# A change to a kernel

A Trainium2 kernel in raw Bass. Each change is traced through the code before it is run; then its result is given, and at the end why.

## The inputs

From the reference program:

~~~python
kernel_name = 'mk_gnn_preln_d4_gnn_r8_034a32'
~~~

The reference program's inputs, by name, type and shape:

~~~text
x: float32 [6250, 128]
src: int32 [100000]
dst: int32 [100000]
edge_attr_64: float32 [100000, 64]
edge_weight: float32 [100000]
edge_weight1: float32 [100000, 1]
L0_gnn_Wf1: float32 [1, 64]
L0_gnn_bf1: float32 [64]
L0_gnn_Wf2: float32 [64, 64]
L0_gnn_bf2: float32 [64]
L0_gnn_Wi1: float32 [128, 128]
L0_gnn_bi1: float32 [128]
L0_gnn_Wi2: float32 [128, 128]
L0_gnn_bi2: float32 [128]
L0_gnn_gamma: float32 [128]
L0_gnn_beta: float32 [128]
L0_gnn_mov_mean: float32 [128]
L0_gnn_mov_var: float32 [128]
L1_gnn_W: float32 [2, 128, 128]
L1_gnn_att_src: float32 [2, 128]
L1_gnn_att_dst: float32 [2, 128]
L1_gnn_bias: float32 [2, 128]
L1_gnn_gamma: float32 [2, 128]
L1_gnn_beta: float32 [2, 128]
L2_gnn_global_state: float32 [64]
L2_gnn_Wm1: float32 [128, 256]
L2_gnn_bm1: float32 [128]
L2_gnn_Wm2: float32 [128, 128]
L2_gnn_bm2: float32 [128]
L2_gnn_Wu1: float32 [128, 320]
L2_gnn_bu1: float32 [128]
L2_gnn_Wu2: float32 [128, 128]
L2_gnn_bu2: float32 [128]
L2_gnn_ln_g: float32 [128]
L2_gnn_ln_b: float32 [128]
L3_gnn_W: float32 [128, 128]
L3_gnn_att_src: float32 [8, 16]
L3_gnn_att_dst: float32 [8, 16]
L3_gnn_bias: float32 [128]
~~~

## The kernel

This version passes the check below. Parts that the changes do not touch are left out, as marked.

~~~python
from contextlib import ExitStack, contextmanager
import concourse.bass as bass
from concourse import mybir
F32 = mybir.dt.float32
I32 = mybir.dt.int32
ALU = mybir.AluOpType
ACT = mybir.ActivationFunctionType
AX = mybir.AxisListType
P = 128
N = 6250
E = 100000
D = 128
EA = 64
NF = 64
NODE_TILES = -(-N // P)
GN = 4
NG = -(-NODE_TILES // GN)
NBP = GN * NG
FULL = N // P
REST = N - FULL * P
EP, EC = 125, 800
G = 8
MAX_TILES = (E + NODE_TILES * (P - 1)) // P
NT = -(-MAX_TILES // (2 * G)) * 2 * G
ITERS = NT // (2 * G)
SLOTS = NT * P
NTP = NT + G
SC = 16
RW = 72
R_DLOC, R_SRC, R_POS, R_W, R_SLOC = 64, 65, 66, 67, 68
AW = D + 8
MW = 132
SKIP = 1 << 20
LN_EPS = 1e-5
BN_EPS = 1e-3
CUTOFF = 8.0
SLOPE = 0.2
PI = 3.141592653589793
class Steps:
    def __init__(self, eng, sem, start=0):
        self.eng, self.sem, self.start, self.n = eng, sem, start, 0
    def then(self, ins):
        ins.then_inc(self.sem, 1)
        self.n += 1
        self.eng.wait_ge(self.sem, self.start + self.n)
def later(i):
    return not (isinstance(i, int) and i == 0)
def looped(eng, n, body):
    body(0, True)
    with eng.Fori(1, n) as i:
        body(i, False)
def gnn(nc, a, out, stop=4):
    ctx = ExitStack()
    names = [0]
    def sem(name):
        names[0] += 1
        return nc.alloc_semaphore(name=f"{name}_{names[0]}")
    @contextmanager
    def stage_of_work():
        before = nc.snapshot_sems()
        yield
        nc.clear_and_free_semaphores(nc.allocated_since(before))
        nc.all_engine_barrier()
    def dram(name, shape, dt=F32):
        return nc.dram_tensor(name, shape, dt, kind="Internal").ap()
    def sbuf(stack, name, shape, dt=F32):
        names[0] += 1
        return stack.enter_context(nc.sbuf_tensor(f"{name}_{names[0]}", shape, dt))
# ... lines 69 to 71 left out
    with ctx:
        def sb(name, shape, dt=F32):
            return sbuf(ctx, name, shape, dt)
        bank = [ctx.enter_context(nc.psum_tensor(f"bank{i}", [P, 512], F32)) for i in range(8)]
# ... lines 76 to 81 left out
        acc_of_d = sb("acc_of_d", [1, NTP], I32)
        acc_of_s = sb("acc_of_s", [1, NTP], I32)
        X = sb("X", [P, NBP, D])
        ACC = sb("ACC", [P, NBP, AW])
# ... lines 86 to 107 left out
        with ExitStack() as tmp:
# ... lines 109 to 140 left out
            with stage_of_work():
# ... lines 142 to 148 left out
                NW = len(vec) + len(mat) + 7
                with nc.Block() as block:
                    @block.sync
                    def _(sp):
                        sp.dma_start(node[0][:, :], a["dst"].rearrange("(p c) -> p c", c=EC)).then_inc(edges_in, 16)
                        sp.dma_start(node[1][:, :], a["src"].rearrange("(p c) -> p c", c=EC)).then_inc(edges_in, 16)
                        sp.dma_start(wt[:, :], a["edge_weight"].rearrange("(p c) -> p c", c=EC)).then_inc(edges_in, 16)
                        sp.dma_start(wf1[:, :], a["L0_gnn_Wf1"].to_broadcast([P, NF])).then_inc(edges_in, 16)
                        sp.dma_start(bf1[:, :], a["L0_gnn_bf1"].unsqueeze(0).to_broadcast([P, NF])).then_inc(edges_in, 16)
                        sp.dma_start(bf2[:, :], a["L0_gnn_bf2"].unsqueeze(0).to_broadcast([P, NF])).then_inc(edges_in, 16)
                        sp.dma_start(wf2[:, :, :], a["L0_gnn_Wf2"].unsqueeze(0).to_broadcast([P, NF, NF])).then_inc(edges_in, 16)
                        for t, v in vec.values():
                            sp.dma_start(t[:, :], v.unsqueeze(0).to_broadcast([P, D])).then_inc(weights_in, 16)
                        for t, v in mat.values():
                            sp.dma_start(t[:, :], v).then_inc(weights_in, 16)
                        for t, v in ((bi1_col, a["L0_gnn_bi1"]), (bu1_col, a["L2_gnn_bu1"]), (gs_col, a["L2_gnn_global_state"])):
                            sp.dma_start(t[:, :], v.rearrange("(p a) -> p a", a=1)).then_inc(weights_in, 16)
                        for t, v in ((wm1, "L2_gnn_Wm1"), (wm2, "L2_gnn_Wm2"), (wu1, "L2_gnn_Wu1"), (wu2, "L2_gnn_Wu2")):
                            sp.dma_start(t[:, :], a[v]).then_inc(weights_in, 16)
                        sp.wait_ge(x_zero, 1)
                        sp.dma_start(X[:, 0:FULL, :], a["x"][0:FULL * P, :].rearrange("(b p) f -> p b f", p=P)).then_inc(filled, 16)
                        sp.dma_start(X[0:REST, FULL, :], a["x"][FULL * P:N, :]).then_inc(filled, 16)
                        sp.wait_ge(pads, 1)
                        sp.dma_start(rec_d.rearrange("(k p j) w -> p k (j w)", p=P, j=G),
                                     pad_rec[:, :].unsqueeze(1).to_broadcast([P, NT // G, G * RW])).then_inc(filled, 16)
                        sp.dma_start(msg_d.rearrange("(k p j) w -> p k (j w)", p=P, j=G),
                                     pad_msg[:, :].unsqueeze(1).to_broadcast([P, NT // G, G * MW])).then_inc(filled, 16)
                        sp.wait_ge(filled, 64)
# ... lines 177 to 206 left out
                    def _(pe):
                        pe.wait_ge(consts, 1)
                        pe.wait_ge(counts_ready, 1)
                        for q in range(2):
                            nc.tensor.matmul(bank[q][:, 0:NODE_TILES], tri[0:EP, :], count[q][:, :], start=True, stop=True)
                            nc.tensor.matmul(bank[2 + q][:, 0:NODE_TILES], ones[0:EP, :], count[q][:, :], start=True,
                                             stop=True).then_inc(offs_in_psum, 1)
                        pe.wait_ge(weights_in, 16 * NW)
                        for n, (w, lo, hi) in enumerate(((wm1, 0, 128), (wm1, 128, 192), (wm1, 192, 256), (wm2, 0, 128))):
                            nc.tensor.transpose(bank[4][0:hi - lo, n * P:n * P + P], w[:, lo:hi], ident[:, :]).then_inc(wT_ready, 1)
                        for n, (w, lo, hi) in enumerate(((wu1, 0, 128), (wu1, 128, 256), (wu1, 256, 320), (wu2, 0, 128))):
                            nc.tensor.transpose(bank[5][0:hi - lo, n * P:n * P + P], w[:, lo:hi], ident[:, :]).then_inc(wT_ready, 1)
                        pe.wait_ge(wT_copied, 1)
                        nc.tensor.matmul(bank[6][:, 0:P], gs_b[:, :], wmcT[:, :], start=True, stop=True)
                        nc.tensor.matmul(bank[7][:, 0:1], wucT[:, :], gs_col[:, :], start=True, stop=True).then_inc(cvec_ready, 1)
                    @block.scalar
                    def _(act):
                        st = Steps(act, steps_a)
                        act.wait_ge(filt_ready, 1)
                        for f in range(NF):
                            if f >= 2:
                                act.wait_ge(tanh_used, f - 1)
                            nc.scalar.activation(th[f % 2][:, :], wt[:, :], ACT.Tanh, bias=fbias[0:EP, f:f + 1],
                                                 scale=fscale[0:EP, f:f + 1]).then_inc(tanh_ready, 1)
                        act.wait_ge(tanh_used, NF)
                        act.wait_ge(cos_ready, 1)
                        st.then(nc.scalar.activation(th[0][:, :], th[1][:, :], ACT.Sin, bias=half_pi[0:EP, :],
                                                     scale=-PI / CUTOFF))
                        act.sem_inc(cos_ready, 1)
                        act.wait_ge(wT_ready, 8)
                        for n, (t, r) in enumerate(((wmaT, P), (wmbT, 64), (wmcT, 64), (wm2T, P))):
                            st.then(nc.scalar.copy(t[:, :], bank[4][0:r, n * P:n * P + P]))
                        for n, (t, r) in enumerate(((wuaT, P), (wubT, P), (wucT, 64), (wu2T, P))):
                            st.then(nc.scalar.copy(t[:, :], bank[5][0:r, n * P:n * P + P]))
                        st.then(nc.scalar.copy(gs_b[:, :], gs_col[:, 0:1].to_broadcast([64, D])))
                        act.sem_inc(wT_copied, 1)
                        act.wait_ge(bnv, 1)
                        st.then(nc.scalar.activation(bn_scale[:, :], bn_scale[:, :], ACT.Sqrt, bias=zero1[:, :]))
                        act.sem_inc(bns, 1)
# ... lines 246 to 335 left out
            with stage_of_work():
# ... lines 337 to 341 left out
                with nc.Block() as block:
                    @block.sync
                    def _(sp):
                        def body(i, first):
                            for h in range(2):
                                if first:
                                    sp.wait_ge(cleared, h + 1)
                                else:
                                    sp.wait_ge(scattered[h], i * (16 * SC))
                                sp.dma_start(rec[h][:, :, 0:EA],
                                             attr_v[:, bass.ds((2 * i + h) * SC, SC), :]).then_inc(attr_in[h], 16)
                        looped(sp, EC // (2 * SC), body)
                    @block.vector
                    def _(dve):
                        def body(i, first):
                            for h in range(2):
                                if first:
                                    nc.vector.memset(rec[h][:, :, EA:RW], 0.0).then_inc(cleared, 1)
                                    dve.wait_ge(cleared, h + 1)
                                else:
                                    dve.wait_ge(scattered[h], i * (16 * SC))
                                nc.vector.tensor_copy(rec[h][:, :, EA:EA + 5], meta[:, bass.ds((2 * i + h) * SC, SC), :]) \
                                    .then_inc(meta_in[h], 1)
                                nc.vector.tensor_copy(ixs[h][:, :], row[0][:, bass.ds((2 * i + h) * SC, SC)]) \
                                    .then_inc(meta_in[h], 1)
                        looped(dve, EC // (2 * SC), body)
                    @block.gpsimd
                    def _(pool):
                        with pool.Fori(0, EC // (2 * SC)) as i:
                            for h in range(2):
                                pool.wait_ge(attr_in[h], i * 16 + 16)
                                pool.sem_inc(tick, 1)
                                pool.wait_ge(meta_in[h], i * 2 + 2)
                                pool.sem_inc(tick, 1)
                                for j in range(SC):
                                    pool.indirect_dma_start(rec_d, bass.IndirectOffsetOnAxis(ap=ixs[h][:, j:j + 1], axis=0),
                                                            rec[h][:, j, :], None).then_inc(scattered[h], 16)
                        for h in range(2):
                            pool.wait_ge(scattered[h], 16 * SC * (EC // (2 * SC)))
        H = sb("H", [P, NBP, AW])
        XI = sb("XI", [P, NBP, D])
        Y = sb("Y", [P, NBP, D])
        def per_tile(t, w=D):
            return t.unsqueeze(2).to_broadcast([P, NBP, w])
        def per_col(t):
            return t[:, :].unsqueeze(1).to_broadcast([P, NBP, D])
# ... lines 388 to 394 left out
                    def _(dve):
                        self.dve, self.st, self.asked, self.done = dve, Steps(dve, steps), asked, done
                        work(self, nc.vector, self.st.then)
                    @block.scalar
                    def _(act):
                        for n, (o, i, f) in enumerate(self.jobs):
                            act.wait_ge(asked, n + 1)
                            nc.scalar.activation(o, i, f, bias=zero1[0:P, :]).then_inc(done, 1)
# ... lines 403 to 421 left out
        def node_product(dst, srcs, ws, w2=None, hidden=None, bias=None):
# ... lines 423 to 426 left out
            with nc.Block() as block:
                @block.vector
                def _(dve):
                    with dve.Fori(0, NG) as g:
                        for n, s in enumerate(srcs):
                            nc.vector.tensor_copy(stage[n][:, :, :], s[:, bass.ds(g * GN, GN), 0:D]).then_inc(staged, 1)
                        if w2 is not None and hidden == "softplus":
                            dve.wait_ge(in_hid, g * 3 + 1)
                            nc.vector.tensor_scalar(hid[:, :], bank[2][:, :], bias[:, 0:1], None, ALU.add).then_inc(steps, 1)
                            dve.wait_ge(steps, g * 4 + 1)
                            nc.vector.tensor_scalar(tmp_e[:, :], hid[:, :], -1.0, None, ALU.mult).then_inc(steps, 1)
                            dve.wait_ge(steps, g * 4 + 2)
                            nc.vector.tensor_tensor(tmp_e[:, :], tmp_e[:, :], hid[:, :], ALU.min).then_inc(steps, 1)
                            dve.wait_ge(steps, g * 4 + 3)
                            dve.sem_inc(in_hid, 1)
                            dve.wait_ge(in_hid, g * 3 + 3)
                            nc.vector.scalar_tensor_tensor(hid[:, :], hid[:, :], 0.0, tmp_e[:, :], ALU.max, ALU.add) \
                                .then_inc(steps, 1)
                            dve.wait_ge(steps, g * 4 + 4)
                            dve.sem_inc(hid_ready, 1)
                        dve.wait_ge(prod, g + 1)
                        nc.vector.tensor_copy(dst[:, bass.ds(g * GN, GN), 0:D],
                                              bank[3][:, :].rearrange("p (j f) -> p j f", f=D)).then_inc(hsteps, 1)
                        dve.wait_ge(hsteps, g + 1)
                @block.tensor
                def _(pe):
                    with pe.Fori(0, NG) as g:
                        for n in range(k):
                            pe.wait_ge(staged, g * k + n + 1)
                            for j in range(GN):
                                ins = nc.tensor.transpose(bank[n][:, j * P:j * P + P], stage[n][:, j, :], ident[:, :])
                            ins.then_inc(turned, 1)
                        pe.wait_ge(turned_sb, g * k + k)
                        if w2 is None:
                            for j in range(GN):
                                for n in range(k):
                                    ins = nc.tensor.matmul(bank[3][:, j * P:j * P + P], stT[n][:, j * P:j * P + P],
                                                           ws[n][:, :], start=(n == 0), stop=(n == k - 1))
                        else:
                            for n in range(k):
                                ins = nc.tensor.matmul(bank[2][:, :], ws[n][:, :], stT[n][:, :], start=(n == 0), stop=(n == k - 1))
                            ins.then_inc(in_hid, 1)
                            pe.wait_ge(hid_ready, g + 1)
                            for j in range(GN):
                                ins = nc.tensor.matmul(bank[3][:, j * P:j * P + P], hid[:, j * P:j * P + P], w2[:, :],
                                                       start=True, stop=True)
                        ins.then_inc(prod, 1)
                @block.scalar
                def _(act):
                    with act.Fori(0, NG) as g:
                        for n in range(k):
                            act.wait_ge(turned, g * k + n + 1)
                            nc.scalar.copy(stT[n][:, :], bank[n][:, :]).then_inc(turned_sb, 1)
                        if w2 is not None and hidden == "relu":
                            act.wait_ge(in_hid, g + 1)
                            nc.scalar.activation(hid[:, :], bank[2][:, :], ACT.Relu, bias=bias[:, 0:1]).then_inc(hid_ready, 1)
                        if w2 is not None and hidden == "softplus":
                            act.wait_ge(in_hid, g * 3 + 2)
                            nc.scalar.activation(tmp_e[:, :], tmp_e[:, :], ACT.Exp, bias=zero1[:, :]).then_inc(turned_sp, 1)
                            act.wait_ge(turned_sp, g + 1)
                            nc.scalar.activation(tmp_e[:, :], tmp_e[:, :], ACT.Ln, bias=one1[:, :]).then_inc(in_hid, 1)
        one1 = sb("one1", [P, 1])
        turned_sp = sem("exp_done")
        Yflat = Y[:, :, :].rearrange("p b f -> p (b f)")
        oh = [Yflat[:, h * G * P:(h + 1) * G * P].rearrange("p (j n) -> p j n", j=G) for h in range(2)]
        ohT = [Yflat[:, (2 + h) * G * P:(3 + h) * G * P] for h in range(2)]
        rows = [sb(f"rows{h}", [P, G, D + 8]) for h in range(2)]
        msgs = [Yflat[:, 4 * G * P + h * G * AW:4 * G * P + (h + 1) * G * AW].rearrange("p (j w) -> p j w", j=G)
                for h in range(2)]
        recs = [sb(f"recs{h}", [P, G, RW]) for h in range(2)]
        ixr = [sb(f"ixr{h}", [P, G], I32) for h in range(2)]
        z = [sb(f"z{h}", [P, G, 8]) for h in range(2)]
        adc = sb("adc", [P, NBP * 16])
        def onehot(dve, h, loc):
            return nc.vector.tensor_tensor(oh[h][:, :, :], iota_row[:, :].unsqueeze(1).to_broadcast([P, G, P]),
                                           loc.to_broadcast([P, G, P]), ALU.is_equal)
        sums = [ACC[:, :, :].rearrange("p b w -> p (b w)"), H[:, :, :].rearrange("p b w -> p (b w)")]
        def both_sums(v, then, w):
            then(v.tensor_tensor(ACC[:, :, 0:w], ACC[:, :, 0:w], H[:, :, 0:w], ALU.add))
        def node_tiles(engine, tiles, i, h):
            return nc.values_load_multi_w_load_instructions(
                tiles[0:1, bass.ds(i * 2 * G + h * G, G)], engines=[engine], min_val=0,
                max_val=(NODE_TILES - 1) * (AW if tiles is not tile_of_d else 1),
                skip_runtime_bounds_check_because="setup cuts them at NODE_TILES - 1")[1]
        def sum_slot(j):
            return bank[4 + j // 3][:, (j % 3) * 136:(j % 3) * 136 + 136]
        def add_sums(dve, i, h, tiles, w, summed, added):
            at = node_tiles(mybir.EngineType.DVE, tiles, i, h)
            dve.wait_ge(summed, i * 2 + h + 1)
            for j in range(G):
                t = i * 2 * G + h * G + j
                acc = sums[j % 2][:, bass.ds(at[j], w)]
                if j >= 2 or h or later(i):
                    dve.wait_ge(added, t - 1)
                nc.vector.tensor_tensor(acc, acc, sum_slot(j)[:, 0:w], ALU.add).then_inc(added, 1)
        def ahead(h):
            return (1, 0) if h == 0 else (0, 1)
        def turn_onehot(pe, i, h, oh_ready, turned, ohT_ready):
            pe.wait_ge(oh_ready[h], i + 1)
            if later(i) or h:
                pe.wait_ge(ohT_ready, i * 4 + 2 * h)
            for j in range(G):
                ins = nc.tensor.transpose(bank[j // 4][:, (j % 4) * P:(j % 4) * P + P], oh[h][:, j, :], ident[:, :])
                if j % 4 == 3:
                    ins.then_inc(turned, 1)
        def copy_turned(act, i, h, turned, ohT_ready, ohT_used):
            if later(i):
                act.wait_ge(ohT_used[h], i)
            for n in range(2):
                act.wait_ge(turned, i * 4 + 2 * h + n + 1)
                nc.scalar.copy(ohT[h][:, n * 512:n * 512 + 512], bank[n][:, :]).then_inc(ohT_ready, 1)
        def layer0_dst_pass():
            rec_in, oh_ready, ohT_used, scaled, sent, kept = ([sem(f"{n}{h}") for h in range(2)] for n in
                                                              ("rec_in", "oh_ready", "ohT_used", "scaled", "sent", "kept"))
            turned, ohT_ready, picked, psum_free = sem("turned"), sem("ohT_ready"), sem("picked"), sem("psum_free")
            cleared = sem("cleared")
            fields = XI[:, :, :].rearrange("p b f -> p (b f)")[:, 0:NT * 5].rearrange("p (t k) -> p t k", k=5)
            rec_v = rec_d.rearrange("(k p j) w -> k p (j w)", p=P, j=G)
            with nc.Block() as block:
                @block.sync
                def _(sp):
                    def body(i, first):
                        for h in range(2):
                            if not first:
                                sp.wait_ge(kept[h], i)
                            sp.dma_start(recs[h][:, :, :].rearrange("p j w -> p (j w)"),
                                         rec_v[bass.ds(2 * i + h, 1)].rearrange("k p w -> (k p) w")).then_inc(rec_in[h], 16)
                    looped(sp, ITERS, body)
                @block.vector
                def _(dve):
                    def prepare(i, h):
                        t = i * 2 * G + h * G
                        dve.wait_ge(rec_in[h], i * 16 + 16)
                        nc.vector.tensor_copy(fields[:, bass.ds(t, G), :], recs[h][:, :, EA:EA + 5]).then_inc(kept[h], 1)
                        dve.wait_ge(kept[h], i + 1)
                        if later(i):
                            dve.wait_ge(ohT_used[h], i)
                        onehot(dve, h, fields[:, bass.ds(t, G), 0:1]).then_inc(oh_ready[h], 1)
                    def finish(i, h):
                        t = i * 2 * G + h * G
                        if later(i):
                            dve.wait_ge(sent[h], i * (16 * G))
                        nc.vector.tensor_copy(rows[h][:, :, D:D + 1], fields[:, bass.ds(t, G), R_SLOC - EA:R_SLOC - EA + 1]) \
# ... lines 570 to 579 left out
                        dve.wait_ge(scaled[h], i * 4 + 4)
                        dve.sem_inc(psum_free, 1)
                    for h in range(2):
                        nc.vector.memset(rows[h][:, :, D:D + 8], 0.0).then_inc(cleared, 1)
                    dve.wait_ge(cleared, 2)
                    prepare(0, 0)
                    def body(i, last):
                        finish_after = (0, 1)
                        for h in finish_after:
                            nh, step = ahead(h)
                            if not (last and h == 1):
                                prepare(i + step, nh)
                            finish(i, h)
# ... lines 593 to 596 left out
                    for n in range(2):
                        dve.wait_ge(kept[n], ITERS)
                    nc.vector.tensor_copy(dloc[:, 0:NT].unsqueeze(2), fields[:, :, 0:1])
                    nc.vector.tensor_copy(src_ix[:, :].unsqueeze(2), fields[:, :, 1:2].bitcast(I32))
                @block.tensor
                def _(pe):
                    def pick(i, h):
                        at = node_tiles(mybir.EngineType.PE, tile_of_d, i, h)
                        if later(i) or h:
                            pe.wait_ge(psum_free, i * 2 + h)
                        for j in range(G):
                            if j % 4 == 0:
                                pe.wait_ge(ohT_ready, i * 4 + 2 * h + j // 4 + 1)
                            ins = nc.tensor.matmul(bank[2 + j // 4][:, (j % 4) * P:(j % 4) * P + P],
                                                   ohT[h][:, j * P:j * P + P], Hflat[:, bass.ds(at[j] * AW, D)],
                                                   start=True, stop=True)
                            if j % 4 == 3:
                                ins.then_inc(picked, 1)
                        pe.wait_ge(picked, i * 4 + 2 * h + 2)
                        pe.sem_inc(ohT_used[h], 1)
                    turn_onehot(pe, 0, 0, oh_ready, turned, ohT_ready)
                    def body(i, last):
                        for h in range(2):
                            nh, step = ahead(h)
                            if not (last and h == 1):
                                turn_onehot(pe, i + step, nh, oh_ready, turned, ohT_ready)
                            pick(i, h)
                    body(0, False)
                    with pe.Fori(1, ITERS - 1) as i:
                        body(i, False)
                    body(ITERS - 1, True)
                @block.scalar
                def _(act):
                    looped(act, ITERS, lambda i, first: [copy_turned(act, i, h, turned, ohT_ready, ohT_used)
                                                         for h in range(2)])
                @block.gpsimd
                def _(pool):
                    with pool.Fori(0, ITERS) as i:
                        for h in range(2):
                            pool.wait_ge(scaled[h], i * 4 + 4)
                            pool.sem_inc(poolt, 1)
                            for j in range(G):
                                pool.indirect_dma_start(
                                    msg_d, bass.IndirectOffsetOnAxis(ap=ixr[h][:, j:j + 1], axis=0),
                                    rows[h][:, j, 0:MW], None, bounds_check=SLOTS - 1, oob_is_err=False).then_inc(sent[h], 16)
                    for h in range(2):
                        pool.wait_ge(sent[h], 16 * G * ITERS)
        poolt = sem("pool_tick")
        Hflat = sums[1]
        def layer0_src_pass():
            msg_in, oh_ready, used = ([sem(f"{n}{h}") for h in range(2)] for n in ("msg_in", "oh_ready", "used"))
            summed, added = sem("summed"), sem("added")
            msg_v = msg_d.rearrange("(k p j) w -> k p (j w)", p=P, j=G)
            with nc.Block() as block:
                @block.sync
                def _(sp):
                    def body(i, first):
                        for h in range(2):
                            if not first:
                                sp.wait_ge(used[h], i)
                            sp.dma_start(rows[h][:, :, :].rearrange("p j w -> p (j w)")[:, 0:G * MW],
                                         msg_v[bass.ds(2 * i + h, 1)].rearrange("k p w -> (k p) w")).then_inc(msg_in[h], 16)
                    looped(sp, ITERS, body)
                sent_msgs = [rows[h][:, :, :].rearrange("p j w -> p (j w)")[:, 0:G * MW].rearrange("p (j w) -> p j w", w=MW)
                        for h in range(2)]
                @block.vector
                def _(dve):
                    def prepare(i, h):
                        dve.wait_ge(msg_in[h], i * 16 + 16)
                        if later(i):
                            dve.wait_ge(used[h], i)
                        onehot(dve, h, sent_msgs[h][:, :, D:D + 1]).then_inc(oh_ready[h], 1)
                    prepare(0, 0)
                    def body(i, last):
                        for h in range(2):
                            nh, step = ahead(h)
                            if not (last and h == 1):
                                prepare(i + step, nh)
                            add_sums(dve, i, h, acc_of_s, D, summed, added)
                    body(0, False)
                    with dve.Fori(1, ITERS - 1) as i:
                        body(i, False)
                    body(ITERS - 1, True)
                @block.tensor
                def _(pe):
                    def body(i, first):
                        for h in range(2):
                            pe.wait_ge(oh_ready[h], i + 1)
                            if not (first and h == 0):
                                pe.wait_ge(added, i * 2 * G + h * G)
                            for j in range(G):
                                ins = nc.tensor.matmul(sum_slot(j)[:, 0:D], oh[h][:, j, :], sent_msgs[h][:, j, 0:D],
                                                       start=True, stop=True)
                            ins.then_inc(summed, 1)
                            pe.wait_ge(summed, i * 2 + h + 1)
                            pe.sem_inc(used[h], 1)
                    looped(pe, ITERS, body)
        def gather_rows(pool, i, h, first, table, w, msg_ready, ix_ready, rows_in):
            if not first:
                pool.wait_ge(msg_ready[h], i)
                pool.sem_inc(poolt, 1)
            nc.gpsimd.tensor_copy(ixr[h][:, :], src_ix[:, bass.ds(i * 2 * G + h * G, G)]).then_inc(ix_ready, 1)
            pool.wait_ge(ix_ready, i * 2 + h + 1)
            pool.sem_inc(poolt, 1)
            for j in range(G):
                pool.indirect_dma_start(rows[h][:, j, 0:w], None, table,
                                        bass.IndirectOffsetOnAxis(ap=ixr[h][:, j:j + 1], axis=0)).then_inc(rows_in[h], 16)
        def gat_pass(table, heads):
            w, c = D + heads, D // heads
            rows_in, oh_ready, ohT_used, used, msg_ready = ([sem(f"{n}{h}") for h in range(2)] for n in
                                                            ("rows_in", "oh_ready", "ohT_used", "used", "msg_ready"))
            ix_ready, turned, ohT_ready, picked, logits, probs, zst, summed, added = (
                sem(n) for n in ("ix_ready", "turned", "ohT_ready", "picked", "logits", "probs", "zst", "summed", "added"))
            with nc.Block() as block:
                @block.gpsimd
                def _(pool):
                    looped(pool, ITERS, lambda i, first: [gather_rows(pool, i, h, first, table, w, msg_ready, ix_ready, rows_in)
                                                          for h in range(2)])
                @block.vector
                def _(dve):
                    def prepare(i, h):
                        if later(i):
                            dve.wait_ge(used[h], i)
                        onehot(dve, h, dloc[:, bass.ds(i * 2 * G + h * G, G)].unsqueeze(2)).then_inc(oh_ready[h], 1)
                    prepare(0, 0)
                    def body(i, first):
                        for h in range(2):
                            dve.wait_ge(rows_in[h], i * (16 * G) + 16 * G)
                            dve.wait_ge(picked, i * 2 + h + 1)
                            zz = z[h][:, :, 0:heads]
                            ps = bank[2 + h][:, 0:G * 2 * heads].rearrange("p (j k) -> p j k", j=G)
                            st = Steps(dve, zst, i * 6 + h * 3)
                            st.then(nc.vector.tensor_tensor(zz, rows[h][:, :, D:w], ps[:, :, 0:heads], ALU.add))
                            st.then(nc.vector.scalar_tensor_tensor(zz, zz, SLOPE, zz, ALU.mult, ALU.max))
                            st.then(nc.vector.tensor_tensor(zz, zz, ps[:, :, heads:2 * heads], ALU.subtract))
                            nc.vector.tensor_scalar(zz, zz, 0.0, None, ALU.min).then_inc(logits, 1)
                            dve.wait_ge(probs, i * 2 + h + 1)
                            split = "p j (k c) -> p j k c"
                            nc.vector.tensor_tensor(msgs[h][:, :, 0:D].rearrange(split, c=c),
                                                    rows[h][:, :, 0:D].rearrange(split, c=c),
                                                    msgs[h][:, :, D:w].unsqueeze(3).to_broadcast([P, G, heads, c]),
                                                    ALU.mult).then_inc(msg_ready[h], 1)
                            nh, step = ahead(h)
                            prepare(i + step, nh)
                            add_sums(dve, i, h, acc_of_d, w, summed, added)
                    looped(dve, ITERS, body)
                @block.scalar
                def _(act):
                    copy_turned(act, 0, 0, turned, ohT_ready, ohT_used)
                    def body(i, first):
                        for h in range(2):
                            act.wait_ge(logits, i * 2 + h + 1)
                            if not first:
                                act.wait_ge(used[h], i)
                            nc.scalar.activation(msgs[h][:, :, D:w], z[h][:, :, 0:heads], ACT.Exp, bias=zero1[:, :]) \
                                .then_inc(probs, 1)
                            nh, step = ahead(h)
                            copy_turned(act, i + step, nh, turned, ohT_ready, ohT_used)
                    looped(act, ITERS, body)
                @block.tensor
                def _(pe):
                    def pick(i, h):
                        turn_onehot(pe, i, h, oh_ready, turned, ohT_ready)
                        at = node_tiles(mybir.EngineType.PE, tile_of_d, i, h)
                        if later(i):
                            pe.wait_ge(msg_ready[h], i)
                        for j in range(G):
                            if j % 4 == 0:
                                pe.wait_ge(ohT_ready, i * 4 + 2 * h + j // 4 + 1)
                            ins = nc.tensor.matmul(bank[2 + h][:, j * 2 * heads:(j + 1) * 2 * heads],
                                                   ohT[h][:, j * P:j * P + P], adc[:, bass.ds(at[j] * (2 * heads), 2 * heads)],
                                                   start=True, stop=True)
                        ins.then_inc(picked, 1)
                        pe.wait_ge(picked, i * 2 + h + 1)
                        pe.sem_inc(ohT_used[h], 1)
                    pick(0, 0)
                    def body(i, first):
                        for h in range(2):
                            pe.wait_ge(msg_ready[h], i + 1)
                            if not (first and h == 0):
                                pe.wait_ge(added, i * 2 * G + h * G)
                            for j in range(G):
                                ins = nc.tensor.matmul(sum_slot(j)[:, 0:w], oh[h][:, j, :], msgs[h][:, j, 0:w],
                                                       start=True, stop=True)
                            ins.then_inc(summed, 1)
                            pe.wait_ge(summed, i * 2 + h + 1)
                            pe.sem_inc(used[h], 1)
                            nh, step = ahead(h)
                            pick(i + step, nh)
                    looped(pe, ITERS, body)
        def mlp_pass(table):
            w = D + 1
            rec_in, rows_in, oh_ready, used, ones_in, hid_ready = ([sem(f"{n}{h}") for h in range(2)] for n in
                                                          ("rec_in", "rows_in", "oh_ready", "used", "ones_in", "hid_ready"))
            pe_tick = sem("pe_tick")
            ix_ready, turned, at_ready, prod, added_rows, summed, added = (
                sem(n) for n in ("ix_ready", "turned", "at_ready", "prod", "added_rows", "summed", "added"))
            rec_v = rec_d.rearrange("(k p j) w -> k p (j w)", p=P, j=G)
            with nc.Block() as block:
                @block.gpsimd
                def _(pool):
                    looped(pool, ITERS, lambda i, first: [gather_rows(pool, i, h, first, table, D, hid_ready, ix_ready, rows_in)
                                                          for h in range(2)])
                @block.sync
                def _(sp):
                    def body(i, first):
                        for h in range(2):
                            if not first:
                                sp.wait_ge(used[h], i)
                            sp.dma_start(recs[h][:, :, :].rearrange("p j w -> p (j w)"),
                                         rec_v[bass.ds(2 * i + h, 1)].rearrange("k p w -> (k p) w")).then_inc(rec_in[h], 16)
                    looped(sp, ITERS, body)
                @block.vector
                def _(dve):
                    def prepare(i, h):
                        if later(i):
                            dve.wait_ge(used[h], i)
                        onehot(dve, h, dloc[:, bass.ds(i * 2 * G + h * G, G)].unsqueeze(2)).then_inc(oh_ready[h], 1)
                    def body(i, first):
                        for h in range(2):
                            dve.wait_ge(rows_in[h], i * (16 * G) + 16 * G)
                            for n in range(2):
                                dve.wait_ge(prod, i * 4 + 2 * h + n + 1)
                                hv = rows[h][:, 4 * n:4 * n + 4, 0:D]
                                nc.vector.tensor_tensor(hv, hv, bank[2 + n][:, :].rearrange("p (j f) -> p j f", f=D),
                                                        ALU.add).then_inc(added_rows, 1)
                            nh, step = ahead(h)
                            prepare(i + step, nh)
                            add_sums(dve, i, h, acc_of_d, w, summed, added)
                    for h in range(2):
                        nc.vector.memset(msgs[h][:, :, D:D + 8], 1.0).then_inc(ones_in[h], 1)
                        dve.wait_ge(ones_in[h], 1)
                    prepare(0, 0)
                    looped(dve, ITERS, body)
                @block.scalar
                def _(act):
                    def copy_attr(i, h):
                        if later(i) or h:
                            act.wait_ge(prod, i * 4 + 2 * h)
                        for n in range(2):
                            act.wait_ge(turned, i * 4 + 2 * h + n + 1)
                            nc.scalar.copy(ohT[0][0:EA, n * 512:n * 512 + 512], bank[n][0:EA, :]).then_inc(at_ready, 1)
                    copy_attr(0, 0)
                    def body(i, last):
                        for h in range(2):
                            act.wait_ge(added_rows, i * 4 + 2 * h + 2)
                            if later(i):
                                act.wait_ge(used[h], i)
                            nc.scalar.activation(msgs[h][:, :, 0:D], rows[h][:, :, 0:D], ACT.Relu, bias=zero1[:, :]) \
                                .then_inc(hid_ready[h], 1)
                            nh, step = ahead(h)
                            if not (last and h == 1):
                                copy_attr(i + step, nh)
                    body(0, False)
                    with act.Fori(1, ITERS - 1) as i:
                        body(i, False)
                    body(ITERS - 1, True)
                @block.tensor
                def _(pe):
                    for h in range(2):
                        pe.wait_ge(ones_in[h], 1)
                    def edge_part(i, h):
                        pe.wait_ge(rec_in[h], i * 16 + 16)
                        if later(i) or h:
                            pe.wait_ge(at_ready, i * 4 + 2 * h)
                        pe.sem_inc(pe_tick, 1)
                        for j in range(G):
                            ins = nc.tensor.transpose(bank[j // 4][0:EA, (j % 4) * P:(j % 4) * P + P],
                                                      recs[h][:, j, 0:EA], ident[:, :])
                            if j % 4 == 3:
                                ins.then_inc(turned, 1)
                        if later(i) or h:
                            pe.wait_ge(added_rows, i * 4 + 2 * h)
                        for j in range(G):
                            if j % 4 == 0:
                                pe.wait_ge(at_ready, i * 4 + 2 * h + j // 4 + 1)
                            ins = nc.tensor.matmul(bank[2 + j // 4][:, (j % 4) * P:(j % 4) * P + P],
                                                   ohT[0][0:EA, j * P:j * P + P], wmbT[:, :], start=True, stop=True)
                            if j % 4 == 3:
                                ins.then_inc(prod, 1)
                    edge_part(0, 0)
                    def body(i, last):
                        for h in range(2):
                            pe.wait_ge(oh_ready[h], i + 1)
                            pe.wait_ge(hid_ready[h], i + 1)
                            if later(i) or h:
                                pe.wait_ge(added, i * 2 * G + h * G)
                            for j in range(G):
                                ins = nc.tensor.matmul(sum_slot(j)[:, 0:w], oh[h][:, j, :], msgs[h][:, j, 0:w],
                                                       start=True, stop=True)
                            ins.then_inc(summed, 1)
                            pe.wait_ge(summed, i * 2 + h + 1)
                            pe.sem_inc(used[h], 1)
                            nh, step = ahead(h)
                            if not (last and h == 1):
                                edge_part(i + step, nh)
                    body(0, False)
                    with pe.Fori(1, ITERS - 1) as i:
                        body(i, False)
                    body(ITERS - 1, True)
        def store_table(table, src, w):
            stored = sem("stored")
            with nc.Block() as block:
                @block.sync
                def _(sp):
                    sp.dma_start(table.rearrange("(b p) w -> p b w", p=P), src[:, :, 0:w]).then_inc(stored, 16)
                    sp.wait_ge(stored, 16)
        small = {n: sb(n, [P, NBP, 8]) for n in ("a_src", "a_dst", "p_self")}
        gmax, gmax_all = sb("gmax", [P, 8]), sb("gmax_all", [P, 8])
# ... lines 906 to 922 left out
                def _(pool):
                    pool.partition_all_reduce(gmax_all[:, 0:heads], gmax[:, 0:heads], P, bass.bass_isa.ReduceOp.max) \
                        .then_inc(reduced, 1)
                    pool.wait_ge(reduced, 1)
# ... lines 927 to 943 left out
        def sb_small(n, heads):
            return small[n][:, :, :].rearrange("p b k -> p (b k)")[:, 0:NBP * heads]
        def flat3(n, heads):
            return sb_small(n, heads).rearrange("p (b k) -> p b k", k=heads)
        def gat_finish(v, then, heads, bias, o):
            c = D // heads
# ... lines 950 to 1044 left out
            def _(sp):
                sp.dma_start(out[0:FULL * P, :].rearrange("(b p) f -> p b f", p=P), X[:, 0:FULL, :]).then_inc(written, 16)
                sp.dma_start(out[FULL * P:N, :], X[0:REST, FULL, :]).then_inc(written, 16)
                sp.wait_ge(written, 32)
STOP = 4
def kernel(**inputs):
# ... lines 1051 to 1056 left out
    for name, value in inputs.items():
# ... lines 1058 to 1061 left out
        args[name] = nc.dram_tensor(f"in_{name}_dram", v.shape, _mybir.dt.from_np(v.dtype), kind="ExternalInput").ap()
    out = nc.dram_tensor("out_0_dram", (N, D), F32, kind="ExternalOutput").ap()
# ... lines 1064 to 1067 left out
~~~

## The check

Each version is built for the chip and then run in the instruction-level simulator with its race detector on. The run must end, and the outputs must be finite and agree with the reference within bounds. A version can fail by a data race, a semaphore race, a deadlock, NaN or inf, wrong values, a read of memory that it has not written, or a refusal by the build. The simulator fills memory that was never written with NaN and refuses most reads of bytes that still belong to an earlier tile.

## Change 1, to the kernel above

~~~diff
--- before.py
+++ after.py
@@ -508,9 +508,11 @@
                 tiles[0:1, bass.ds(i * 2 * G + h * G, G)], engines=[engine], min_val=0,
                 max_val=(NODE_TILES - 1) * (AW if tiles is not tile_of_d else 1),
                 skip_runtime_bounds_check_because="setup cuts them at NODE_TILES - 1")[1]
-        def sum_slot(j):
-            return bank[4 + j // 3][:, (j % 3) * 136:(j % 3) * 136 + 136]
-        def add_sums(dve, i, h, tiles, w, summed, added):
+        def sum_slot(h, j):
+            return bank[2 + 3 * h + j // 3][:, (j % 3) * AW:(j % 3) * AW + AW]
+        def before(i, h):
+            return (i, 0) if h else (i - 1, 1)
+        def add_sums(dve, i, h, tiles, w, summed, added, two_sets=True):
             at = node_tiles(mybir.EngineType.DVE, tiles, i, h)
             dve.wait_ge(summed, i * 2 + h + 1)
             for j in range(G):
@@ -518,7 +520,7 @@
                 acc = sums[j % 2][:, bass.ds(at[j], w)]
                 if j >= 2 or h or later(i):
                     dve.wait_ge(added, t - 1)
-                nc.vector.tensor_tensor(acc, acc, sum_slot(j)[:, 0:w], ALU.add).then_inc(added, 1)
+                nc.vector.tensor_tensor(acc, acc, sum_slot(h if two_sets else 1, j)[:, 0:w], ALU.add).then_inc(added, 1)
         def ahead(h):
             return (1, 0) if h == 0 else (0, 1)
         def turn_onehot(pe, i, h, oh_ready, turned, ohT_ready):
@@ -682,10 +684,10 @@
                     def body(i, first):
                         for h in range(2):
                             pe.wait_ge(oh_ready[h], i + 1)
-                            if not (first and h == 0):
-                                pe.wait_ge(added, i * 2 * G + h * G)
+                            if not first:
+                                pe.wait_ge(added, i * 2 * G + h * G - G)
                             for j in range(G):
-                                ins = nc.tensor.matmul(sum_slot(j)[:, 0:D], oh[h][:, j, :], sent_msgs[h][:, j, 0:D],
+                                ins = nc.tensor.matmul(sum_slot(h, j)[:, 0:D], oh[h][:, j, :], sent_msgs[h][:, j, 0:D],
                                                        start=True, stop=True)
                             ins.then_inc(summed, 1)
                             pe.wait_ge(summed, i * 2 + h + 1)
@@ -703,6 +705,8 @@
                                         bass.IndirectOffsetOnAxis(ap=ixr[h][:, j:j + 1], axis=0)).then_inc(rows_in[h], 16)
         def gat_pass(table, heads):
             w, c = D + heads, D // heads
+            def picks(h):
+                return bank[4 + 3 * h][:, 2 * AW:2 * AW + G * 2 * heads]
             rows_in, oh_ready, ohT_used, used, msg_ready = ([sem(f"{n}{h}") for h in range(2)] for n in
                                                             ("rows_in", "oh_ready", "ohT_used", "used", "msg_ready"))
             ix_ready, turned, ohT_ready, picked, logits, probs, zst, summed, added = (
@@ -721,10 +725,12 @@
                     prepare(0, 0)
                     def body(i, first):
                         for h in range(2):
+                            nh, step = ahead(h)
+                            prepare(i + step, nh)
                             dve.wait_ge(rows_in[h], i * (16 * G) + 16 * G)
                             dve.wait_ge(picked, i * 2 + h + 1)
                             zz = z[h][:, :, 0:heads]
-                            ps = bank[2 + h][:, 0:G * 2 * heads].rearrange("p (j k) -> p j k", j=G)
+                            ps = picks(h).rearrange("p (j k) -> p j k", j=G)
                             st = Steps(dve, zst, i * 6 + h * 3)
                             st.then(nc.vector.tensor_tensor(zz, rows[h][:, :, D:w], ps[:, :, 0:heads], ALU.add))
                             st.then(nc.vector.scalar_tensor_tensor(zz, zz, SLOPE, zz, ALU.mult, ALU.max))
@@ -736,22 +742,22 @@
                                                     rows[h][:, :, 0:D].rearrange(split, c=c),
                                                     msgs[h][:, :, D:w].unsqueeze(3).to_broadcast([P, G, heads, c]),
                                                     ALU.mult).then_inc(msg_ready[h], 1)
-                            nh, step = ahead(h)
-                            prepare(i + step, nh)
-                            add_sums(dve, i, h, acc_of_d, w, summed, added)
+                            if h or not first:
+                                add_sums(dve, *before(i, h), acc_of_d, w, summed, added)
                     looped(dve, ITERS, body)
+                    add_sums(dve, ITERS - 1, 1, acc_of_d, w, summed, added)
                 @block.scalar
                 def _(act):
                     copy_turned(act, 0, 0, turned, ohT_ready, ohT_used)
                     def body(i, first):
                         for h in range(2):
+                            nh, step = ahead(h)
+                            copy_turned(act, i + step, nh, turned, ohT_ready, ohT_used)
                             act.wait_ge(logits, i * 2 + h + 1)
                             if not first:
                                 act.wait_ge(used[h], i)
                             nc.scalar.activation(msgs[h][:, :, D:w], z[h][:, :, 0:heads], ACT.Exp, bias=zero1[:, :]) \
                                 .then_inc(probs, 1)
-                            nh, step = ahead(h)
-                            copy_turned(act, i + step, nh, turned, ohT_ready, ohT_used)
                     looped(act, ITERS, body)
                 @block.tensor
                 def _(pe):
@@ -763,7 +769,7 @@
                         for j in range(G):
                             if j % 4 == 0:
                                 pe.wait_ge(ohT_ready, i * 4 + 2 * h + j // 4 + 1)
-                            ins = nc.tensor.matmul(bank[2 + h][:, j * 2 * heads:(j + 1) * 2 * heads],
+                            ins = nc.tensor.matmul(picks(h)[:, j * 2 * heads:(j + 1) * 2 * heads],
                                                    ohT[h][:, j * P:j * P + P], adc[:, bass.ds(at[j] * (2 * heads), 2 * heads)],
                                                    start=True, stop=True)
                         ins.then_inc(picked, 1)
@@ -772,17 +778,17 @@
                     pick(0, 0)
                     def body(i, first):
                         for h in range(2):
+                            nh, step = ahead(h)
+                            pick(i + step, nh)
                             pe.wait_ge(msg_ready[h], i + 1)
-                            if not (first and h == 0):
-                                pe.wait_ge(added, i * 2 * G + h * G)
+                            if not first:
+                                pe.wait_ge(added, i * 2 * G + h * G - G)
                             for j in range(G):
-                                ins = nc.tensor.matmul(sum_slot(j)[:, 0:w], oh[h][:, j, :], msgs[h][:, j, 0:w],
+                                ins = nc.tensor.matmul(sum_slot(h, j)[:, 0:w], oh[h][:, j, :], msgs[h][:, j, 0:w],
                                                        start=True, stop=True)
                             ins.then_inc(summed, 1)
                             pe.wait_ge(summed, i * 2 + h + 1)
                             pe.sem_inc(used[h], 1)
-                            nh, step = ahead(h)
-                            pick(i + step, nh)
                     looped(pe, ITERS, body)
         def mlp_pass(table):
             w = D + 1
@@ -820,14 +826,16 @@
                                 hv = rows[h][:, 4 * n:4 * n + 4, 0:D]
                                 nc.vector.tensor_tensor(hv, hv, bank[2 + n][:, :].rearrange("p (j f) -> p j f", f=D),
                                                         ALU.add).then_inc(added_rows, 1)
+                            if h or not first:
+                                add_sums(dve, *before(i, h), acc_of_d, w, summed, added, two_sets=False)
                             nh, step = ahead(h)
                             prepare(i + step, nh)
-                            add_sums(dve, i, h, acc_of_d, w, summed, added)
                     for h in range(2):
                         nc.vector.memset(msgs[h][:, :, D:D + 8], 1.0).then_inc(ones_in[h], 1)
                         dve.wait_ge(ones_in[h], 1)
                     prepare(0, 0)
                     looped(dve, ITERS, body)
+                    add_sums(dve, ITERS - 1, 1, acc_of_d, w, summed, added, two_sets=False)
                 @block.scalar
                 def _(act):
                     def copy_attr(i, h):
@@ -839,14 +847,14 @@
                     copy_attr(0, 0)
                     def body(i, last):
                         for h in range(2):
+                            nh, step = ahead(h)
+                            if not (last and h == 1):
+                                copy_attr(i + step, nh)
                             act.wait_ge(added_rows, i * 4 + 2 * h + 2)
                             if later(i):
                                 act.wait_ge(used[h], i)
                             nc.scalar.activation(msgs[h][:, :, 0:D], rows[h][:, :, 0:D], ACT.Relu, bias=zero1[:, :]) \
                                 .then_inc(hid_ready[h], 1)
-                            nh, step = ahead(h)
-                            if not (last and h == 1):
-                                copy_attr(i + step, nh)
                     body(0, False)
                     with act.Fori(1, ITERS - 1) as i:
                         body(i, False)
@@ -877,19 +885,19 @@
                     edge_part(0, 0)
                     def body(i, last):
                         for h in range(2):
+                            nh, step = ahead(h)
+                            if not (last and h == 1):
+                                edge_part(i + step, nh)
                             pe.wait_ge(oh_ready[h], i + 1)
                             pe.wait_ge(hid_ready[h], i + 1)
                             if later(i) or h:
                                 pe.wait_ge(added, i * 2 * G + h * G)
                             for j in range(G):
-                                ins = nc.tensor.matmul(sum_slot(j)[:, 0:w], oh[h][:, j, :], msgs[h][:, j, 0:w],
+                                ins = nc.tensor.matmul(sum_slot(1, j)[:, 0:w], oh[h][:, j, :], msgs[h][:, j, 0:w],
                                                        start=True, stop=True)
                             ins.then_inc(summed, 1)
                             pe.wait_ge(summed, i * 2 + h + 1)
                             pe.sem_inc(used[h], 1)
-                            nh, step = ahead(h)
-                            if not (last and h == 1):
-                                edge_part(i + step, nh)
                     body(0, False)
                     with pe.Fori(1, ITERS - 1) as i:
                         body(i, False)
~~~

### Trace

1. Hunks in order.
 - `sum_slot(h, j)`: h=0 uses banks 2-4, h=1 banks 5-7, with stride AW=136. `before(i, h)` is new, and `add_sums` gains `two_sets`.
 - layer0_src_pass: the PE wait on `added` drops by G, and slots go by h.
 - gat_pass: `picks(h)` is in bank 4 or 7 from column 272. DVE `prepare`, ACT `copy_turned` and PE `pick` move to the body's start. `add_sums` runs one half-step late, with one call after the loop.
 - mlp_pass: slots fixed to banks 5-7, `add_sums` half a step late, `copy_attr` and `edge_part` moved to the front.

2. Shapes. j runs 0..7, so j//3 is 0..2. Slots 6 and 7 take columns 0..271 of bank 4 or 7. `picks` ends at 272 + 16*heads, which is 400 at heads=8, under 512. Each w is at most 136. No matmul crosses a bank. Every one has `start=True, stop=True`, so clearing written bits harms no accumulation.

3. Does layer0_src_pass overwrite an unread slot? PE at (i,0) waits `added` ≥ 16i-8, which is exactly the count after (i-1,0). At (i,1) it waits 16i, the count after (i-1,1). At i=0 both sets are fresh. With i=1: 8, then 16. The DVE adds of (i,0) read banks 2-4 while PE writes 5-7. `oh[0]` is rewritten only after `used[0]` ≥ i+1. Closed by the two counts; the sets are disjoint by bank as well.

4. Delayed indices. At body(0,1), `before` gives (0,0): tiles 0..7, `summed` ≥ 1, and j=0,1 need no wait. At symbolic (1,0) it gives (0,1): t=8..15, `summed` ≥ 2, `added` ≥ t-1. The call after the loop covers (ITERS-1,1), with `summed` ≥ 2*ITERS. Every half is added once, in order, and the `t - 1` wait keeps adds t and t-2 on one accumulator ordered.

5. Can gat_pass deadlock? Take trip 1, h=0. DVE `prepare(1,1)` needs `used[1]` ≥ 1, from PE sum(0,1). That sum needs `msg_ready[1]` ≥ 1, issued in DVE body(0,1), and `added` is not awaited on the first trip. PE pick(1,1) needs `oh_ready[1]` ≥ 2 from that `prepare`, and `msg_ready[1]` ≥ 1. ACT copy_turned(1,1) needs `ohT_used[1]` ≥ 1 and `turned` 7 and 8; PE supplies the latter before its matmuls need `ohT_ready`. ACT then waits `logits` ≥ 3, which DVE gives after `picked` ≥ 3, from pick(1,0) in PE body(0,1). DVE waits `probs` ≥ 3, multiplies, then needs `summed` ≥ 2, already past. PE sum(1,0) waits `added` ≥ 8, made by DVE body(0,1). No cycle. On the last trip `prepare(ITERS,0)` reads dloc NT..NT+7, which NTP=NT+G evidently allows for, as before the change.

6. SBUF buffers in gat_pass. Exp writes `msgs[h]` after `used[h]` ≥ i; the multiply follows `probs`. `oh[nh]` is rewritten after `used[nh]`, and the transposes reading the old one precede that sum on PE; the Trainium skill's tensor engine page says matmuls complete in program order. `ohT[h]` is protected by `ohT_used[h]`. Closed.

7. PSUM banks 4 and 7 in gat_pass. Do picks and sums of one bank meet on different engines? Take (i,0), i ≥ 1:
 - PE: `pick(i + step, nh)` is pick(i,1), writing bank 7 columns 272 on. Its waits are `oh_ready[1]` ≥ i+1, `msg_ready[1]` ≥ i, and `ohT_ready` up to 4i+4.
 - DVE: `add_sums(dve, *before(i, h), ...)` is (i-1,1); its j=6,7 read bank 7 columns 0..271 after `summed` ≥ 2i.
 - `summed` = 2i is reached by PE before pick(i,1) begins, so it does not hold the read until the pick ends.
 - The latest `picked` wait on DVE there is `i * 2 + h + 1` = 2i+1, for pick(i,0). Pick(i,1) is 2i+2, awaited only in body(i,1).
 - `probs` ≥ 2i+1 comes after ACT copy_turned(i,1), hence after the transposes, but the pick matmuls follow `ohT_ready`, the same copy. They are not ordered before `probs`.
 - In the other direction, pick(i,1) waits on no `added` value that covers (i-1,1); that wait, 16i, comes only before sum(i,1).
 Nothing orders the PE write with the DVE read in bank 7, over all 128 partitions. Bank 4 mirrors it: pick(i+1,0) in PE body(i,1) against add_sums(i,0) in DVE body(i,1).

8. Does the disjointness of columns save step 7? For byte overlap, yes: 0..271 and 272 on never meet, so no value is overwritten. For the bank, no: the Trainium skill's PSUM page says a TensorE write and a VectorE read in one bank and quadrant collide even at disjoint columns, and that guarding goes by bank × quadrant. Before the change picks had banks 2 and 3 alone, so this sharing is new.

9. Does timing keep them apart? After the second `ohT_ready`, PE has four small matmuls left. DVE still needs Exp on ACT, a 1024-element multiply and six adds before slot 6. That is a likely gap of a microsecond or so, not an order. A check of actual overlap might see none; a check of order by bank would see it.

10. Other accesses to banks 4 and 7. DVE reads `picks(h)` before `msg_ready[h]` = i+1, and PE sum(i,h) waits for that. Picks are read after `picked`, which follows earlier sums on PE. Both ordered.

11. mlp_pass. PE edge_part(i,0) in body(i-1,1) needs `added_rows` ≥ 4i; DVE gives that before its delayed add. Sum(i-1,1) waits `added` ≥ 16(i-1)+8, from add_sums(i-1,0) in DVE body(i-1,1), which needs only `summed` ≥ 2i-1. Then `prepare(i,0)` needs `used[0]` ≥ i, given. ACT copy_attr(i,0) needs `prod` ≥ 4i, from edge_part(i-1,1), already done. Products are in banks 2-3 and sums in 5-7. `recs[0]` is refilled after `used[0]` and read afterwards. No cycle, no shared bank.

12. Weighing. Arithmetic, indices, semaphore counts and progress hold in all three passes. The one fault is in gat_pass: PE pick and DVE sum reads share banks 4 and 7 with no ordering semaphore. It is possible rather than certain, since the bytes are disjoint and the usual timing separates them. The forecast is a PSUM bank race, with a substantial chance of passing if only bytes or actual overlap are judged.

Verdict before the run: it fails with a data race (chance of passing: 51 in 100).

### Result

The version failed with a data race.

~~~text
PsumBankConflict: PSUM bank conflict (core 0): DVE READ(bank4) and the earlier PE WRITE(bank4) both use PSUM bank 4, partitions 0-31, and nothing orders them: the earlier instruction is PE instruction #2787 and engine DVE is only synchronized with PE instructions through #2779.
Prior Instruction I-3829 :  PE Matmult out=[dt.float32@bank4_set+286:[[512, 128], [1, 2]]] in=[dt.float32@adc_157_set:R[PE_tmp_3827][[832, 128], [1, 2]], dt.float32@Y_138_set+2944:[[6656, 128], [1, 128]]] start_tensor_calc=True stop_tensor_calc=True tile_size=(128, 128) tile_position=(0, 0)  update:S[picked_238]++1
Current Instruction I-3166 : DVE TensorTensor out=[dt.float32@ACC_10_set:R[DVE_tmp_3169][[7072, 128], [1, 129]]] in=[dt.float32@ACC_10_set:R[DVE_tmp_3169][[7072, 128], [1, 129]], dt.float32@bank4_set:[[512, 128], [1, 129]]] op=AluOpType.add  update:S[added_243]++1
~~~

## Trying a fix

Step 7's mirror case: the PE WRITE at bank4+286 is the j=7 matmul of `pick(i+1,0)` with heads=1, instruction #2787; the DVE READ is slot 6 of `add_sums(i,0)`, synchronized only through #2779. The add has to wait for that pick's `picked` count.

~~~diff
--- before.py
+++ after.py
@@ -744,4 +744,5 @@
                                                     ALU.mult).then_inc(msg_ready[h], 1)
                             if h or not first:
+                                dve.wait_ge(picked, i * 2 + h + 2)
                                 add_sums(dve, *before(i, h), acc_of_d, w, summed, added)
                     looped(dve, ITERS, body)
~~~

The new wait covers pick(i,1) for bank 7 and pick(i+1,0) for bank 4. PE issues each before sum(i,h) and needs nothing from the delayed add, so no cycle arises. The last trip asks for 2*ITERS+1, exactly the number of picks. Later PE writes to the bank start with a sum, which waits on `added`. The call after the loop reads only banks 5-7, clear of the last pick. A hidden fault in later passes remains the main risk. Chance of passing: 90 in 100.

The patched version passed the check.

The run bears out that waiting for the next half's `picked` count orders the bank's users; the patched version was not run on a chip. The patch cures the fault and keeps the two sets and the late adds. The wait stands before all eight adds, though only j=6 and 7 read the shared bank. The printed passes show no other place to mend.

## Why change 1 failed

The deciding rule, in the Trainium skill's PSUM page, guards by bank and 32-partition quadrant, so disjoint columns do not help. The earlier kernel kept picks in banks 2 and 3 and sums in 4 to 6, so no sum read met a pick's bank. By that page a chip would raise PSUM_COLLISION and may read wrong data if the two overlap in time; whether they would is not run.

The trace in hindsight. Step 7 decided it, with step 8 supplying the bank-level rule. Bank 4 is met before the bank 7 case that step 7 worked out, since PE body(0,1) already issues pick(1,0) while DVE body(0,1) adds (0,0).

The failing run settles the doubt in steps 9 and 12: the checker judges order by bank, not byte overlap. Step 9's microsecond gap is an estimate, not run. Step 5 relied on the length of `dloc`, whose allocation is left out ("evidently allows"). The patched version's pass agrees with step 5's finding of no cycle, now with one more wait on DVE.

To carry over. When a change moves a matmul result into spare columns of a PSUM bank that another engine still reads, look for a semaphore ordering every write against every read of that bank and quadrant, because disjoint columns do not separate them.
